# A change to a kernel

A Trainium2 kernel in raw Bass. Each change is traced through the code before it is run; then its result is given, and at the end why.

## The inputs

The reference program's inputs, by name, type and shape:

~~~text
L0_attn_x: float32 [2, 2048, 256]
L0_attn_ln1_w: float32 [256]
L0_attn_ln1_b: float32 [256]
L0_attn_q_w: float32 [64, 256]
L0_attn_q_b: float32 [64]
L0_attn_k_w: float32 [64, 256]
L0_attn_k_b: float32 [64]
L0_attn_v_w: float32 [256, 256]
L0_attn_v_b: float32 [256]
L0_attn_o_w: float32 [256, 256]
L0_attn_o_b: float32 [256]
L0_attn_ln2_w: float32 [256]
L0_attn_ln2_b: float32 [256]
L0_attn_f1_w: float32 [1024, 256]
L0_attn_f1_b: float32 [1024]
L0_attn_f2_w: float32 [256, 1024]
L0_attn_f2_b: float32 [256]
L0_ffn_gate_w: float32 [8, 256]
L0_ffn_w1: float32 [8, 1024, 256]
L0_ffn_b1: float32 [8, 1024]
L0_ffn_w2: float32 [8, 256, 1024]
L0_ffn_b2: float32 [8, 256]
L0_c: float32 [2, 256]
L0_wmod: float32 [256, 1536]
~~~

## The kernel

This version passes the check below. Parts that the changes do not touch are left out, as marked.

~~~python
from contextlib import ExitStack
import numpy as np
import concourse.bass as bass
from concourse import mybir
F32 = mybir.dt.float32
F32R = mybir.dt.float32r
BF16 = mybir.dt.bfloat16
I32 = mybir.dt.int32
U32 = mybir.dt.uint32
ALU = mybir.AluOpType
ACT = mybir.ActivationFunctionType
AX_X = mybir.AxisListType.X
P = 128
LN_EPS = 1e-5
ATTN_EPS = 1e-6
DVE_ROUND = 67
POOL_ROUND = 9
def adaln_moe_program(nc, x, c, wmod, wqk, qk_b, ln1_w, ln1_b, v_w, v_b, o_w, o_b, ln2_w, ln2_b,
                      f1, f1_b, f2, f2_b, gate, w1, b1, w2, b2, out):
    B, N, D = x.shape
    KD = D // P
    H = f1.shape[-1]
    MH = H // P
    E = w1.shape[0]
    T = B * N
    TT = 2
    NT = B * TT
    GB = TT * P
    GW = NT * P
    NG = N // GB
    NF = wqk.shape[-1] // 2
# ... lines 32 to 39 stand in the diff
        def sb(name, shape, dt=F32):
            return ctx.enter_context(nc.sbuf_tensor(name, shape, dt))
        at = {}
        def sb_marked(name, shape, dt=F32):
            t = sb(name, shape, dt)
            at[name] = nc.sbuf_base - int(np.prod(shape[1:])) * 4
            return t
        def sb_over(name, shape, under, off=0):
            return nc.alloc_sbuf_tensor_at(name, shape, F32, offset=at[under] + off)
# ... lines 49 to 54 left out
        up_hi = [sb(f"up_hi{s}", [P, KD, H], F32R) for s in (0, 1)]
        up_lo = [sb_marked(f"up_lo{s}", [P, KD, H], F32R) for s in (0, 1)]
# ... lines 57 to 68 left out
        gb_bc = sb("gb_bc", [P, 2, D])
# ... lines 70 to 74 left out
        b1_cur = sb("b1_cur", [P, MH])
        b2_cur = sb("b2_cur", [P, D])
        ones = sb("ones", [P, P])
        ident = sb("ident", [P, P])
# ... lines 79 to 82 left out
        slot_base = sb("slot_base", [P, E])
        neg_half = sb("neg_half", [P, NT])
        xa = sb("xa", [P, NT, D])
        hob = sb("hob", [P, NT, D])
        xn1 = sb("xn1", [P, NT, D])
        xt1_hi, xt1_lo = (sb(f"xt1_{s}", [P, KD, GW], F32R) for s in ("hi", "lo"))
        xt2_hi = sb_marked("xt2_hi", [P, KD, GW], F32R)
# ... lines 90 to 96 stand in the diff
        val = sb("val", [P, NT, DV])
        state = sb("state", [P, B, DV])
        h2 = sb("h2", [P, NT, D])
        xn2 = sb("xn2", [P, NT, D])
# ... lines 101 to 103 left out
        act_hi = sb_marked("act_hi", [P, MH, GW], F32R)
        act_lo = sb_marked("act_lo", [P, MH, GW], F32R)
        RING = 4
# ... lines 107 to 123 left out
        place = sb("place", [P, NT, E])
        place2 = sb("place2", [P, 2, NT, E])
        pos = sb("pos", [P, 2 * NT])
# ... lines 127 to 151 stand in the diff
        v_raw = x2[:, 0:2, :]
        o_raw = x2[:, 2:4, :]
        wqk_raw = res[:, 0, :].rearrange("p (k n) -> p k n", k=KD)
        wvo_raw = hob[:, 0:2, :]
        rep = sb_over("rep", [P, 8, P], "xt2_hi")
        cvec = sb("cvec", [P, KD, B])
        csig = sb("csig", [P, KD, B])
        TP = [bank("tp0"), bank("tp1")]
        AT = [bank("at0"), bank("at1"), bank("at2")]
        FF = [bank("ff0"), bank("ff1")]
        YP = bank("yp")
        mod_bank = [TP[0], TP[1], FF[0], FF[1], FF[0], FF[1]]
# ... lines 164 to 171 stand in the diff
                s[name] = sem(name)
            return s[name]
        for name in """ld_c ld_mod ld_mod_rest ld_vec ld_attn ld_ffn ld_first ld_rows consts mod_w mod_c silu_e silu_rep mod_mm mod_copied mod_ready
                prep_vec wvo_mm wvo_raw_ready wprep ffn_bias ffn_bias_mm bias_ready first_hi first_set pool_step dve_step
# ... lines 176 to 189 left out
        def alone(eng):
            eng.sem_inc(s["passed"], 1)
        def group_of(src, b, g):
            return src.rearrange("b (g t p) d -> b g p t d", t=TT, p=P)[b, g]
        def bc(ap, shape):
            return ap.broadcast_to(shape)
# ... lines 196 to 204 stand in the diff
            wmod_in = wmod.rearrange("(k p) n -> p k n", p=P)
            sp.dma_start(cvec[:], c).then_inc(s["ld_c"], 16)
# ... lines 207 to 248 left out
            store_x2(NG - 2)
            load_residual(NG - 1)
            store_x2(NG - 1)
            sp.wait_ge(s["h3_ready"], NG)
            sp.wait_ge(s["res_ready"], NG)
# ... lines 254 to 280 stand in the diff
            def product(dst, lhs, rhs, chunks):
                last = None
                for k in range(chunks):
                    lh, ll = lhs(k)
                    rh, rl = rhs(k)
                    pe.matmul(dst, lh, rh, start=(k == 0), stop=False)
# ... lines 287 to 293 stand in the diff
            def mod_products(n, b):
                for k in range(KD):
                    last = pe.matmul(mod_bank[2 * n + b][:], rep[:, B * k + b, :], wmod_raw[:, k, 512 * n:512 * n + 512],
                                     start=(k == 0), stop=(k == KD - 1))
                last.then_inc(s["mod_mm"], 1)
# ... lines 299 to 301 left out
            for k in range(KD):
                for n in range(KD):
                    last = pe.matmul(FF[1][:, D * k:D * k + D], v_raw[:, n, P * k:P * k + P], o_raw[:, n, :],
                                     start=(n == 0), stop=(n == KD - 1))
            last.then_inc(s["wvo_mm"], 1)
            pe.wait_ge(s["ld_vec"], 16 * 5)
            for k in range(KD):
                last = pe.matmul(YP[:, D:D + 1], wqk_raw[:, k, :], vec[:, LN1B.start + k:LN1B.start + k + 1],
# ... lines 310 to 314 left out
            for k in range(KD):
                last = pe.matmul(YP[:, 0:D], rep[:, 6 + k, :], o_raw[:, k, :], start=False, stop=(k == KD - 1))
            last.then_inc(s["wvo_mm"], 1)
# ... lines 318 to 321 left out
            def ffn_bias():
                pe.wait_ge(s["ld_ffn"], 16 * 6)
                for m in range(MH):
                    for k in range(KD):
                        last = pe.matmul(YP[:, F1B.start + m:F1B.start + m + 1], raw_up[:, k, P * m:P * m + P],
                                         vec[:, LN2B.start + k:LN2B.start + k + 1], start=(k == 0), stop=(k == KD - 1))
                last.then_inc(s["ffn_bias_mm"], 1)
            def transpose_group(src, banks, done):
                for k in range(KD):
                    for t in range(NT):
                        last = pe.transpose(banks[k][:, P * t:P * t + P], src[:, t, P * k:P * k + P], ident[:])
                    last.then_inc(s[done], 1)
# ... lines 334 to 345 left out
            def t3(g, A):
# ... lines 347 to 349 left out
                else:
                    pe.wait_ge(s["h2_ready"], NG)
                    pe.wait_ge(s["state_ready"], NG * B)
                transpose_group(h3, TP, "t3_done")
            def queries_keys(a):
                pe.wait_ge(s["t1_hi"], a * KD + KD)
                pe.wait_ge(s["t1_lo"], a * KD + KD)
                product(AT[0][:], lambda k: (wqk_hi[:, k, :], wqk_lo[:, k, :]),
                        lambda k: (xt1_hi[:, k, :], xt1_lo[:, k, :]), KD).then_inc(s["qk_done"], 1)
            def route(g):
                pe.wait_ge(s["t3_copied"], g * KD + KD)
                pe.wait_ge(s["x2_ready"], g * B + B)
                for t in range(NT):
                    for k in range(KD):
                        last = pe.matmul(YP[:, E * t:E * t + E], h3t[:, k, P * t:P * t + P], gate_sb[:, k, :],
                                         start=(k == 0), stop=(k == KD - 1))
                last.then_inc(s["gate_done"], 1)
            def values(a):
                for j in range(2):
                    for t in (2 * j, 2 * j + 1):
                        tok = slice(P * t, P * t + P)
                        last = product(AT[1 + j][:, D * (t % 2):D * (t % 2) + D],
# ... lines 372 to 374 left out
            def ffn_up(f, chunks, first=False):
                for m in chunks:
# ... lines 377 to 381 left out
                    hid = slice(P * m, P * m + P)
# ... lines 383 to 426 left out
            def carry(a, b):
                for t in range(TT):
                    last = pe.matmul(carry_bank[b][:, 0:DV], kt[:, TT * b + t, :], val[:, TT * b + t, :],
                                     start=(t == 0), stop=(t == TT - 1))
                last.then_inc(s["kv_done"], 1)
# ... lines 432 to 499 left out
            with pe.Fori(2, NG - 1) as i:
                iteration(i, True, True, True, True)
            iteration(NG - 1, True, True, True, False)
# ... lines 503 to 550 stand in the diff
            def step(ins):
# ... lines 552 to 558 stand in the diff
            def normed(kind, n, src, dst):
                act.wait_ge(s[SHIFTED[kind]], n + 1)
                for t in range(NT):
                    last = act.activation(dst[:, t, 0:D], src[:, t, 0:D], ACT.Identity, bias=shift[kind][:, t:t + 1],
                                          scale=rstd[kind][:, t:t + 1])
                    if t == TT - 1:
                        last.then_inc(s[NORMED[kind]], 1)
                last.then_inc(s[NORMED[kind]], 1)
# ... lines 567 to 584 left out
            def mod_copies(n):
                for b in range(B):
                    act.wait_ge(s["mod_mm"], 2 * n + b + 1)
                    act.activation(mod[:, b, 2 * n:2 * n + 2, :].rearrange("p j d -> p (j d)"), mod_bank[2 * n + b][:],
                                   ACT.Copy).then_inc(s["mod_copied"], 1)
# ... lines 590 to 593 left out
            def head(hi, banks, done, sem_out, base):
                for k in range(KD):
                    act.wait_ge(s[done], base + k + 1)
                    act.activation(hi[:, k, :], banks[k][:], ACT.Copy).then_inc(s[sem_out], 1)
            def gelu(f, chunks):
                for m in chunks:
                    act.wait_ge(s["ff1_done"], f * MH + m + 1)
                    act.wait_ge(s["act_split"], f * MH + max(0, m - RING + 1))
# ... lines 602 to 604 left out
            def iteration(i, A, F, G, NEXT, first=False):
# ... lines 606 to 610 left out
                if A:
                    act.wait_ge(s["elu_min"], i + 1)
                    act.activation(elu[:], elu[:], ACT.Exp).then_inc(s["elu_exp"], 1)
# ... lines 614 to 646 left out
                if A:
                    act.wait_ge(s["ff1_done"], i * MH)
# ... lines 649 to 656 left out
            iteration(NG - 1, True, True, True, False)
            iteration(NG, False, True, True, False)
            act.wait_ge(s["ld_first"], 32)
            act.activation(up_hi[0][:], first_up[:], ACT.Copy).then_inc(s["first_hi"], 1)
            act.activation(down_hi[0][:], first_down[:], ACT.Copy).then_inc(s["first_hi"], 1)
# ... lines 662 to 709 stand in the diff
            step(V.memset(kz[:], 0.0))
            step(V.memset(val[:, :, D:DV], 1.0))
            step(V.memset(neg_half[:], -0.5))
            step(V.memset(ones_bf[:], 1.0))
            step(V.memset(h3[:, :, META:ROW], 0.0))
# ... lines 715 to 729 left out
            for n, src in enumerate((LN1B, VB)):
                for k in range(KD):
                    V.tensor_scalar(rep[:, 4 + 2 * n + k, :], ones[:], vec[:, src.start + k:src.start + k + 1], None,
                                    ALU.mult).then_inc(s["prep_vec"], 1)
            def norm_stats(kind, n, src):
# ... lines 735 to 742 left out
                V.tensor_scalar(neg_mean[kind][:], mv[kind][:, :, 0], -1.0, None, ALU.mult).then_inc(s[VE[kind]], 1)
                V.tensor_scalar(ve[kind][:], mv[kind][:, :, 1], LN_EPS, None, ALU.add).then_inc(s[VE[kind]], 1)
# ... lines 745 to 758 left out
            def modulate(rows_, n, normed, one_plus, shift_row, done):
# ... lines 760 to 764 left out
                for b in range(B):
                    part = rows_[:, TT * b:TT * b + TT, 0:D]
                    last = V.tensor_tensor(part, part, mod[:, b, shift_row:shift_row + 1, :].broadcast_to([P, TT, D]),
                                           ALU.add)
                last.then_inc(s[done], 1)
            stats_x(0)
            for b in range(B):
                dve.wait_ge(s["mod_mm"], b + 1)
                step(V.tensor_copy(mod[:, b, SA, :], mod_bank[b][:, 0:D]))
                V.tensor_scalar(mod[:, b, CA, :], mod_bank[b][:, D:2 * D], 1.0, None, ALU.add).then_inc(s["mod_ready"], 1)
            def floor_gate(row, scratch, done):
# ... lines 776 to 782 left out
                V.scalar_tensor_tensor(g, g, 0.25, scratch, ALU.max, ALU.mult).then_inc(s[done], 1)
# ... lines 784 to 933 left out
            def iteration(i, A, F, G, NEXT, first=False):
# ... lines 935 to 953 left out
                if first:
                    dve.wait_ge(s["ffn_bias_mm"], 1)
                    V.tensor_tensor(f1b[:], f1b[:], YP[:, F1B], ALU.add).then_inc(s["bias_ready"], 1)
# ... lines 957 to 1011 left out
            with dve.Fori(2, NG - 1) as i:
                base[0] = (i - 2) * DVE_ROUND
                iteration(i, True, True, True, True)
            assert steps[0] - start == DVE_ROUND, steps[0] - start
            base[0] = (NG - 4) * DVE_ROUND
# ... lines 1017 to 1103 stand in the diff
            G_ = nc.gpsimd
            steps = [0]
            base = [0]
            def step(ins):
                steps[0] += 1
# ... lines 1109 to 1115 stand in the diff
            step(G_.memset(below[:], 1.0))
            step(G_.memset(pad_rows[:], 0.0))
            settle()
            step(G_.affine_select(out=ident[:], in_=ident[:], compare_op=ALU.not_equal, fill=1.0, base=0,
# ... lines 1120 to 1123 left out
            step(G_.affine_select(out=below[:], in_=below[:], compare_op=ALU.is_gt, fill=0.0, base=0,
                                  pattern=[[1, P]], channel_multiplier=-1))
            step(G_.iota(expert_id[:], pattern=[[1, E]], base=0, channel_multiplier=0,
                         allow_small_or_imprecise_dtypes=True))
            step(G_.iota(slot_base[:], pattern=[[CAP, E]], base=0, channel_multiplier=0,
# ... lines 1129 to 1135 stand in the diff
            G_.memset(e2[:], 0.0).then_inc(s["pads_ready"], 1)
            pool.drain().then_inc(s["consts"], 1)
            def power(kind, n):
# ... lines 1139 to 1144 left out
            def modulate(dst, one_plus, shift, done):
# ... lines 1146 to 1149 left out
                for b in range(B):
                    part = dst[:, TT * b:TT * b + TT, 0:D]
                    last = G_.tensor_tensor(part, part, mod[:, b, shift:shift + 1, :].broadcast_to([P, TT, D]), ALU.add)
                last.then_inc(s[done], 1)
# ... lines 1154 to 1169 left out
            def residual(a):
# ... lines 1171 to 1178 left out
                G_.tensor_tensor(res[:], res[:], h2[:], ALU.add).then_inc(s["res_ready"], 1)
            def load_up(e):
                G_.dma_start(raw_up[:], w1[e].rearrange("(k p) n -> p k n", p=P)).then_inc(s["up_loaded"], 16)
            def load_down(e):
                G_.dma_start(raw_down[:], w2[e].rearrange("(m p) n -> p m n", p=P)).then_inc(s["down_loaded"], 16)
            def iteration(i, A, F, G, NEXT, first=False):
# ... lines 1185 to 1199 left out
                if G and not F:
                    pool.wait_ge(s["gate_done"], NG)
# ... lines 1202 to 1204 left out
            pool.wait_ge(s["dve_step"], 7)
# ... lines 1206 to 1222 left out
            iteration(NG, False, True, True, False)
            pool.wait_ge(s["act_split"], NG * MH)
            load_down(1)
            iteration(NG + 1, False, False, True, False)
# ... lines 1227 to 1232 stand in the diff
                                      bass.IndirectOffsetOnAxis(ap=skip_u[:, 0:1], axis=0),
                                      pad_rows[:, t, 0:D], None, bounds_check=T - 1, oob_is_err=False,
                                      compute_op=ALU.add).then_inc(s["summed"], 16)
            pool.wait_ge(s["first_set"], 2)
            G_.memset(e2[:], 0.0).then_inc(s["down_ready"], 1)
# ... lines 1238 to 1247 stand in the diff
                        .then_inc(s["down_hi_ready"], 1)
                    pool.wait_ge(s["up_ready"], e + 2)
                    alone(pool)
# ... lines 1251 to 1254 left out
                    G_.tensor_tensor(down_lo[o][:], raw_down[:], down_hi[o][:].bitcast(F32), ALU.subtract) \
                        .then_inc(s["down_ready"], 1)
# ... lines 1257 to 1272 stand in the diff
def kernel(**inputs):
    import concourse.bacc as bacc
# ... lines 1275 to 1313 left out
~~~

## The check

Each version is built for the chip and then run in the instruction-level simulator with its race detector on. The run must end, and the outputs must be finite and agree with the reference within bounds. A version can fail by a data race, a semaphore race, a deadlock, NaN or inf, wrong values, a read of memory that it has not written, or a refusal by the build. The simulator fills memory that was never written with NaN and refuses most reads of bytes that still belong to an earlier tile.

## Change 1, to the kernel above

~~~diff
--- before.py
+++ after.py
@@ -32,8 +32,8 @@
     DV = D + 2
     META = D
     ROW = D + 8
-    TR = 2 * P
-    CAP = T + TR
+    TWO, THREE = 2, 3
+    CAP = T + THREE * P
     assert B == 2 and KD == 2 and MH == 8 and E == 8 and 2 * NF == P and NG >= 4
     slots = nc.dram_tensor("slots", (E * CAP, ROW), F32, kind="Internal").ap()
     with ExitStack() as ctx:
@@ -90,7 +90,7 @@
         xt2_lo = sb("xt2_lo", [P, KD, GW], F32R)
         h3t = raw_up[:, 0, :].rearrange("p (k n) -> p k n", k=KD)
         probs = raw_up[:, 1, 0:2 * 384].rearrange("p (b n) -> p b n", b=B)
-        elu = sb("elu", [P, GW])
+        elu = sb_marked("elu", [P, GW])
         qk = sb("qk", [P, GW])
         kz = sb("kz", [P, GW])
         kt = sb("kt", [P, NT, P])
@@ -127,25 +127,26 @@
         pos_u = sb("pos_u", [P, 2 * NT], U32)
         next_slot = sb("next_slot", [P, E])
         token = sb("token", [P, NT])
-        cnt_f = sb("cnt_f", [P, 3, E])
-        cnt_i = sb("cnt_i", [P, 3, E], I32)
-        table = sb("table", [P, 3, E], I32)
-        rows = hob[:, :, :].rearrange("p t d -> p (t d)")[:, 0:2 * ROW].rearrange("p (t r) -> p t r", t=2)
-        pad_rows = sb("pad_rows", [P, 2, ROW])
+        COUNT, PAIRS, ODD, UNITS, ALL, HALF = range(6)
+        cnt_f = sb("cnt_f", [P, 6, E])
+        cnt_i = sb("cnt_i", [P, 4, E], I32)
+        table = sb("table", [P, 4, E], I32)
+        rows = hob[:, :, :].rearrange("p t d -> p (t d)")[:, 0:THREE * ROW].rearrange("p (t r) -> p t r", t=THREE)
+        pad_rows = sb("pad_rows", [P, THREE, ROW])
         skip_u = sb("skip_u", [P, 1], U32)
-        meta = sb("meta", [P, 2, 8])
+        meta = sb("meta", [P, THREE, 8])
         cur_e = sb("cur_e", [P, 1])
-        is_e = sb("is_e", [P, 2, 2])
-        w_two = sb("w_two", [P, 2, 2])
-        w_row = sb("w_row", [P, 2])
-        tok_u = sb("tok_u", [P, 2], U32)
-        g_row = xn2[:, 0:2, :]
-        y = xn1[:, 0:2, :]
-        r_ring = h2[:, :, :].rearrange("p t d -> p (t d)").rearrange("p (r n) -> p r n", n=TR)
-        r_hi = act_hi[:, :, 0:TR]
-        r_lo = act_lo[:, :, 0:TR]
-        rt_hi = xt1_hi[:, :, 0:TR]
-        rt_lo = xt1_lo[:, :, 0:TR]
+        is_e = sb("is_e", [P, THREE, 2])
+        w_two = sb("w_two", [P, THREE, 2])
+        w_row = sb("w_row", [P, THREE])
+        tok_u = sb("tok_u", [P, THREE], U32)
+        g_row = xn2[:, 0:THREE, :]
+        y = xn1[:, 0:THREE, :]
+        r_ring = sb_over("r_ring", [P, RING, THREE * P], "elu")
+        r_hi = act_hi[:, :, 0:THREE * P]
+        r_lo = act_lo[:, :, 0:THREE * P]
+        rt_hi = xt1_hi[:, :, 0:THREE * P]
+        rt_lo = xt1_lo[:, :, 0:THREE * P]
         wmod_raw = sb_over("wmod_raw", [P, KD, 6 * D], "act_lo")
         first_up = sb_over("first_up", [P, KD, H], "up_lo0")
         first_down = sb_over("first_down", [P, MH, D], "down_lo0")
@@ -164,8 +165,8 @@
         F1B = slice(D + 8, D + 8 + MH)
         down_bank = [FF[0], FF[1], AT[0], YP]
         carry_bank = [TP[1], YP]
-        up_bank = [FF[0], FF[1], AT[0], AT[1]]
-        y_bank = [YP, AT[2]]
+        up_bank = {TWO: [FF[0], FF[1], AT[0], AT[1]], THREE: [FF[0], FF[1], AT[0]]}
+        y_bank = [YP, AT[2], AT[1]]
         s = {}
         def S(name):
             if name not in s:
@@ -196,9 +197,20 @@
         def flat(ap):
             return ap
         def pad(eng, e):
-            n = eng.value_load(table[0:1, 0, e:e + 1], min_val=0, max_val=T)
-            eng.dma_start(slots[bass.ds(n + e * CAP, TR), :].rearrange("(s p) r -> p s r", p=P),
+            n = eng.value_load(table[0:1, COUNT, e:e + 1], min_val=0, max_val=T)
+            eng.dma_start(slots[bass.ds(n + e * CAP, THREE * P), :].rearrange("(s p) r -> p s r", p=P),
                           pad_rows[:]).then_inc(s["padded"], 16)
+        def expert(eng, e):
+            pairs = eng.value_load(table[0:1, PAIRS, bass.ds(e, 1)], min_val=0, max_val=T // (TWO * P))
+            odd = eng.value_load(table[0:1, ODD, bass.ds(e, 1)], min_val=0, max_val=1)
+            units = eng.value_load(table[0:1, UNITS, bass.ds(e, 1)], min_val=2, max_val=2 + 2 * T // P + 3 * E)
+            return pairs, odd, units
+        def tiles_of(eng, pairs, odd, units, tile):
+            with eng.If(pairs > 0):
+                with eng.Fori(0, pairs) as i:
+                    tile(units + i * TWO, TWO, i)
+            with eng.If(odd > 0):
+                tile(units + pairs * TWO, THREE, pairs)
         block = ctx.enter_context(nc.Block())
         @block.sync
         def _(sp):
@@ -254,27 +266,27 @@
             for e in range(E):
                 sp.dma_start(b2_all[:, e // 4, e % 4, :], b2[e].partition_broadcast(P)).then_inc(s["b2_loaded"], 16)
             sp.wait_ge(s["table_ready"], 1)
-            sp.wait_ge(s["pads_ready"], 3)
+            sp.wait_ge(s["pads_ready"], 4)
             for e in range(E // 2):
                 pad(sp, e)
             sp.wait_ge(s["padded"], 16 * E)
             sp.wait_ge(s["scattered"], 16 * 2 * NT * NG)
             sp.wait_ge(s["x2_stored"], 16 * B * NG)
+            def load_rows(e, u, width, i):
+                sp.wait_ge(s["rt_done"], u)
+                sp.wait_ge(s["meta_read"], u)
+                for t in range(width):
+                    sp.dma_start(rows[:, t, :], slots[bass.ds(e * CAP + i * (TWO * P) + t * P, P), :]) \
+                        .then_inc(s["rows_loaded"], 16)
+                alone(sp)
             with sp.Fori(0, E) as e:
-                tiles = sp.value_load(table[0:1, 1, bass.ds(e, 1)], min_val=1, max_val=T // TR)
-                first = sp.value_load(table[0:1, 2, bass.ds(e, 1)], min_val=1, max_val=2 * T // TR + E)
-                with sp.Fori(0, tiles) as i:
-                    sp.wait_ge(s["rt_done"], first + i)
-                    sp.wait_ge(s["meta_read"], first + i)
-                    sp.dma_start(rows, slots[bass.ds(e * CAP + i * TR, TR), :].rearrange("(s p) r -> p s r", p=P)) \
-                        .then_inc(s["rows_loaded"], 16)
-            tiles = sp.value_load(table[0:1, 1, E - 1:E], min_val=1, max_val=T // TR)
-            first = sp.value_load(table[0:1, 2, E - 1:E], min_val=1, max_val=2 * T // TR + E)
-            sp.wait_ge(s["rt_done"], first + tiles)
-            sp.wait_ge(s["meta_read"], first + tiles)
-            sp.dma_start(rows, slots[0:TR, :].rearrange("(s p) r -> p s r", p=P)).then_inc(s["rows_loaded"], 16)
-            sp.wait_ge(s["summed"], (first + tiles) * 32)
-            sp.wait_ge(s["rows_loaded"], (first + tiles) * 16 + 16)
+                pairs, odd, units = expert(sp, e)
+                tiles_of(sp, pairs, odd, units, lambda u, width, i: load_rows(e, u, width, i))
+            pairs, odd, units = expert(sp, E - 1)
+            end = units + pairs * TWO + odd * THREE
+            load_rows(0, end, TWO, 0)
+            sp.wait_ge(s["summed"], end * 16)
+            sp.wait_ge(s["rows_loaded"], end * 16 + 32)
             alone(sp)
         @block.tensor
         def _(pe):
@@ -287,7 +299,7 @@
                     pe.matmul(dst, lh, rl, start=False, stop=False)
                     last = pe.matmul(dst, ll, rh, start=False, stop=(k == chunks - 1))
                 return last
-            for name, per_tile in (("rt_done", 1), ("l1_done", MH), ("l2_done", 2)):
+            for name, per_tile in (("rt_done", TWO), ("l1_done", TWO * MH), ("l2_done", TWO)):
                 pe.sem_inc(s[name], per_tile)
             pe.wait_ge(s["ld_mod"], 16)
             pe.wait_ge(s["silu_rep"], KD * B)
@@ -503,48 +515,60 @@
             iteration(NG, False, True, True, False)
             iteration(NG + 1, False, False, True, False)
             pe.drain().then_inc(s["phase1_over"], 1)
-            def rows_back(g):
-                pe.wait_ge(s["rows_loaded"], g * 16 + 16)
-                pe.wait_ge(s["rt_lo_done"], g)
+            def rows_back(u):
+                pe.wait_ge(s["rows_loaded"], u * 16 + TWO * 16)
+                pe.wait_ge(s["rt_lo_done"], u)
                 for k in range(KD):
-                    for t in range(2):
-                        last = pe.transpose(TP[0][:, TR * k + P * t:TR * k + P * t + P], rows[:, t, P * k:P * k + P], ident[:])
+                    for t in range(TWO):
+                        last = pe.transpose(TP[0][:, P * (TWO * k + t):P * (TWO * k + t) + P],
+                                            rows[:, t, P * k:P * k + P], ident[:])
+                last.then_inc(s["rt_done"], TWO)
+            def third_back(u):
+                pe.wait_ge(s["rows_loaded"], u * 16 + THREE * 16)
+                pe.wait_ge(s["rt_lo_done"], u)
+                for k in range(KD):
+                    last = pe.transpose(TP[1][:, P * k:P * k + P], rows[:, TWO, P * k:P * k + P], ident[:])
                 last.then_inc(s["rt_done"], 1)
-            def expert_up(g, w):
-                pe.wait_ge(s["rt_hi_done"], g + 1)
-                pe.wait_ge(s["rt_lo_done"], g + 1)
+            def expert_up(u, width, w):
+                pe.wait_ge(s["rt_hi_done"], u + width)
+                pe.wait_ge(s["rt_lo_done"], u + width)
+                banks = up_bank[width]
                 for m in range(MH):
-                    pe.wait_ge(s["relu_done"], g * MH + max(0, m - 3))
+                    pe.wait_ge(s["relu_done"], u * MH + width * max(0, m - len(banks) + 1))
+                    if m == len(up_bank[THREE]):
+                        pe.wait_ge(s["y_ready"], u)
                     hid = slice(P * m, P * m + P)
-                    product(up_bank[m % 4][:, 0:TR], lambda k: (up_hi[w][:, k, hid], up_lo[w][:, k, hid]),
-                            lambda k: (rt_hi[:, k, :], rt_lo[:, k, :]), KD).then_inc(s["l1_done"], 1)
-            def expert_down(g, w):
-                pe.wait_ge(s["y_ready"], g * 2)
-                for t in range(2):
+                    product(banks[m % len(banks)][:, 0:P * width], lambda k: (up_hi[w][:, k, hid], up_lo[w][:, k, hid]),
+                            lambda k: (rt_hi[:, k, 0:P * width], rt_lo[:, k, 0:P * width]), KD) \
+                        .then_inc(s["l1_done"], width)
+            def expert_down(u, width, w):
+                pe.wait_ge(s["y_ready"], u)
+                for t in range(width):
                     for m in range(MH):
                         if t == 0:
-                            pe.wait_ge(s["r_split"], g * MH + m + 1)
+                            pe.wait_ge(s["r_split"], u * MH + width * (m + 1))
                         dst = y_bank[t][:, 0:D]
                         row = slice(P * t, P * t + P)
                         pe.matmul(dst, r_hi[:, m, row], down_hi[w][:, m, :], start=(m == 0), stop=False)
                         pe.matmul(dst, r_hi[:, m, row], down_lo[w][:, m, :], start=False, stop=False)
                         last = pe.matmul(dst, r_lo[:, m, row], down_hi[w][:, m, :], start=False, stop=(m == MH - 1))
                     last.then_inc(s["l2_done"], 1)
+            def expert_tile(u, width, w):
+                if width == THREE:
+                    third_back(u)
+                expert_up(u, width, w)
+                rows_back(u + width)
+                expert_down(u, width, w)
             pe.wait_ge(s["table_ready"], 1)
             pe.wait_ge(s["phase1_over"], 5)
-            rows_back(1)
+            rows_back(TWO)
             with pe.Fori(0, E // 2) as pair:
                 for w in (0, 1):
-                    tiles = pe.value_load(table[0:1, 1, bass.ds(pair * 2 + w, 1)], min_val=1, max_val=T // TR)
-                    first = pe.value_load(table[0:1, 2, bass.ds(pair * 2 + w, 1)], min_val=1, max_val=2 * T // TR + E)
+                    pairs, odd, units = expert(pe, pair * 2 + w)
                     pe.wait_ge(s["up_ready"], pair * 2 + w + 1)
                     pe.wait_ge(s["down_ready"], pair * 2 + w + 1)
                     alone(pe)
-                    with pe.Fori(0, tiles) as i:
-                        g = first + i
-                        expert_up(g, w)
-                        rows_back(g + 1)
-                        last = expert_down(g, w)
+                    tiles_of(pe, pairs, odd, units, lambda u, width, i: expert_tile(u, width, w))
         @block.scalar
         def _(act):
             steps = [0]
@@ -552,7 +576,7 @@
                 steps[0] += 1
                 ins.then_inc(s["act_step"], 1)
                 act.wait_ge(s["act_step"], steps[0])
-            for name, per_tile in (("rt_hi_done", 1), ("relu_done", MH)):
+            for name, per_tile in (("rt_hi_done", TWO), ("relu_done", TWO * MH)):
                 act.sem_inc(s[name], per_tile)
             act.wait_ge(s["ld_c"], 16)
             act.activation(csig[:], cvec[:], ACT.Exp, scale=-1.0).then_inc(s["silu_e"], 1)
@@ -662,48 +686,54 @@
             iteration(NG + 1, False, False, True, False)
             act.drain().then_inc(s["phase1_over"], 1)
             act.wait_ge(s["table_ready"], 1)
-            act.wait_ge(s["pads_ready"], 3)
+            act.wait_ge(s["pads_ready"], 4)
             for e in range(E // 2, E):
                 pad(act, e)
             act.wait_ge(s["phase1_over"], 5)
-            def rows_head(g):
-                act.wait_ge(s["rt_done"], g + 1)
-                act.activation(rt_hi, TP[0][:].rearrange("p (k n) -> p k n", k=KD), ACT.Copy) \
-                    .then_inc(s["rt_hi_done"], 1)
-            rows_head(1)
+            def rows_head(u):
+                act.wait_ge(s["rt_done"], u + TWO)
+                act.activation(rt_hi[:, :, 0:TWO * P], TP[0][:].rearrange("p (k n) -> p k n", k=KD), ACT.Copy) \
+                    .then_inc(s["rt_hi_done"], TWO)
+            def expert_tile(u, width):
+                if width == THREE:
+                    act.wait_ge(s["rt_done"], u + THREE)
+                    act.activation(rt_hi[:, :, TWO * P:THREE * P], TP[1][:, 0:KD * P].rearrange("p (k n) -> p k n", k=KD),
+                                   ACT.Copy).then_inc(s["rt_hi_done"], 1)
+                act.wait_ge(s["l2_done"], u)
+                banks = up_bank[width]
+                for m in range(MH):
+                    src = banks[m % len(banks)][:, 0:P * width]
+                    act.wait_ge(s["l1_done"], u * MH + width * (m + 1))
+                    act.wait_ge(s["r_split"], u * MH + width * max(0, m - RING + 1))
+                    act.activation(r_ring[:, m % RING, 0:P * width], src, ACT.Relu, bias=b1_cur[:, m:m + 1])
+                    act.activation(r_hi[:, m, 0:P * width], src, ACT.Relu, bias=b1_cur[:, m:m + 1]) \
+                        .then_inc(s["relu_done"], width)
+                rows_head(u + width)
+            rows_head(TWO)
             with act.Fori(0, E // 2) as pair:
                 for w in (0, 1):
                     e = pair * 2 + w
-                    tiles = act.value_load(table[0:1, 1, bass.ds(e, 1)], min_val=1, max_val=T // TR)
-                    first = act.value_load(table[0:1, 2, bass.ds(e, 1)], min_val=1, max_val=2 * T // TR + E)
+                    pairs, odd, units = expert(act, e)
                     act.wait_ge(s["up_loaded"], e * 16 + 16)
                     act.activation(up_hi[1 - w][:], raw_up[:], ACT.Copy).then_inc(s["up_hi_ready"], 1)
-                    act.wait_ge(s["relu_done"], first * MH)
+                    act.wait_ge(s["relu_done"], units * MH)
                     act.activation(b1_cur[:], b1_all[:, bass.ds(e, 1), :].rearrange("p e m -> p (e m)"), ACT.Copy) \
                         .then_inc(s["act_step"], 1)
                     act.wait_ge(s["act_step"], e + 1)
-                    with act.Fori(0, tiles) as i:
-                        g = first + i
-                        act.wait_ge(s["l2_done"], g * 2)
-                        for m in range(MH):
-                            act.wait_ge(s["l1_done"], g * MH + m + 1)
-                            act.wait_ge(s["r_split"], g * MH + max(0, m - RING + 1))
-                            act.activation(r_ring[:, m % RING, :], up_bank[m % 4][:, 0:TR], ACT.Relu,
-                                           bias=b1_cur[:, m:m + 1])
-                            act.activation(r_hi[:, m, :], up_bank[m % 4][:, 0:TR], ACT.Relu, bias=b1_cur[:, m:m + 1]) \
-                                .then_inc(s["relu_done"], 1)
-                        rows_head(g + 1)
+                    alone(act)
+                    tiles_of(act, pairs, odd, units, lambda u, width, i: expert_tile(u, width))
         @block.vector
         def _(dve):
             steps = [0]
             base = [0]
-            def step(ins):
-                steps[0] += 1
-                ins.then_inc(s["dve_step"], 1)
+            def step(ins, n=1):
+                steps[0] += n
+                ins.then_inc(s["dve_step"], n)
             def settle():
                 dve.wait_ge(s["dve_step"], base[0] + steps[0])
             V = nc.vector
-            for name, per_tile in (("meta_read", 1), ("r_split", MH), ("rt_lo_done", 1), ("y_ready", 2), ("up_ready", 1)):
+            for name, per_tile in (("meta_read", TWO), ("r_split", TWO * MH), ("rt_lo_done", TWO), ("y_ready", TWO),
+                                   ("up_ready", 1)):
                 dve.sem_inc(s[name], per_tile)
             V.memset(ones[:], 1.0).then_inc(s["mod_c"], 1)
             step(V.memset(state[:], 0.0))
@@ -1017,87 +1047,104 @@
             iteration(NG - 1, True, True, True, False)
             iteration(NG, False, True, True, False)
             iteration(NG + 1, False, False, True, False)
-            step(V.tensor_tensor(cnt_f[:, 0, :], next_slot[:], slot_base[:], ALU.subtract))
-            settle()
-            step(V.tensor_scalar(cnt_f[:, 1, :], cnt_f[:, 0, :], float(TR - 1), None, ALU.add))
-            settle()
-            step(V.tensor_copy(cnt_i[:, 0:2, :], cnt_f[:, 0:2, :]))
-            settle()
-            step(V.tensor_single_scalar(cnt_i[:, 2, :], cnt_i[:, 1, :], TR.bit_length() - 1, ALU.logical_shift_right))
-            settle()
-            step(V.tensor_copy(cnt_f[:, 1, :], cnt_i[:, 2, :]))
-            settle()
-            step(V.tensor_scalar(cnt_f[:, 1, :], cnt_f[:, 1, :], 1.0, None, ALU.max))
-            step(V.memset(cnt_f[:, 2, 0:1], 1.0))
-            settle()
+            step(V.tensor_tensor(cnt_f[:, COUNT, :], next_slot[:], slot_base[:], ALU.subtract))
+            settle()
+            step(V.tensor_scalar(cnt_f[:, ALL, :], cnt_f[:, COUNT, :], float(P - 1), None, ALU.add))
+            settle()
+            step(V.tensor_copy(cnt_i[:, 0, :], cnt_f[:, ALL, :]))
+            settle()
+            step(V.tensor_single_scalar(cnt_i[:, 1, :], cnt_i[:, 0, :], P.bit_length() - 1, ALU.logical_shift_right))
+            settle()
+            step(V.tensor_copy(cnt_f[:, ALL, :], cnt_i[:, 1, :]))
+            settle()
+            step(V.tensor_scalar(cnt_f[:, ALL, :], cnt_f[:, ALL, :], float(TWO), None, ALU.max))
+            settle()
+            step(V.tensor_copy(cnt_i[:, 2, :], cnt_f[:, ALL, :]))
+            settle()
+            step(V.tensor_single_scalar(cnt_i[:, 3, :], cnt_i[:, 2, :], 1, ALU.logical_shift_right))
+            settle()
+            step(V.tensor_copy(cnt_f[:, HALF, :], cnt_i[:, 3, :]))
+            step(V.memset(cnt_f[:, UNITS, 0:1], float(TWO)))
+            settle()
+            step(V.tensor_scalar(cnt_f[:, PAIRS, :], cnt_f[:, HALF, :], -2.0, None, ALU.mult))
+            settle()
+            step(V.tensor_tensor(cnt_f[:, ODD, :], cnt_f[:, ALL, :], cnt_f[:, PAIRS, :], ALU.add))
+            settle()
+            step(V.tensor_tensor(cnt_f[:, PAIRS, :], cnt_f[:, HALF, :], cnt_f[:, ODD, :], ALU.subtract))
             for e in range(1, E):
-                step(V.tensor_tensor(cnt_f[:, 2, e:e + 1], cnt_f[:, 2, e - 1:e], cnt_f[:, 1, e - 1:e], ALU.add))
-                settle()
-            V.tensor_copy(table[:], cnt_f[:]).then_inc(s["table_ready"], 1)
+                step(V.tensor_tensor(cnt_f[:, UNITS, e:e + 1], cnt_f[:, UNITS, e - 1:e], cnt_f[:, ALL, e - 1:e], ALU.add))
+                settle()
+            V.tensor_copy(table[:], cnt_f[:, 0:4, :]).then_inc(s["table_ready"], 1)
             step(V.memset(cur_e[:], -1.0))
             settle()
             dve.drain().then_inc(s["phase1_over"], 1)
             dve.wait_ge(s["table_ready"], 1)
             dve.wait_ge(s["phase1_over"], 5)
             dve.wait_ge(s["b2_loaded"], 16 * E)
-            def rows_rest(g):
-                dve.wait_ge(s["rt_hi_done"], g + 1)
-                V.tensor_tensor(rt_lo, TP[0][:].rearrange("p (k n) -> p k n", k=KD), rt_hi.bitcast(F32),
-                                ALU.subtract).then_inc(s["rt_lo_done"], 1)
-            def take_meta(g):
-                dve.wait_ge(s["rows_loaded"], g * 16 + 16)
-                V.tensor_copy(meta[:], rows[:, :, META:ROW]).then_inc(s["meta_read"], 1)
-            take_meta(1)
-            rows_rest(1)
+            def rows_rest(u):
+                dve.wait_ge(s["rt_hi_done"], u + TWO)
+                V.tensor_tensor(rt_lo[:, :, 0:TWO * P], TP[0][:].rearrange("p (k n) -> p k n", k=KD),
+                                rt_hi[:, :, 0:TWO * P].bitcast(F32), ALU.subtract).then_inc(s["rt_lo_done"], TWO)
+            def take_meta(u):
+                dve.wait_ge(s["rows_loaded"], u * 16 + TWO * 16)
+                V.tensor_copy(meta[:, 0:TWO, :], rows[:, 0:TWO, META:ROW]).then_inc(s["meta_read"], TWO)
+            def expert_tile(e, u, width):
+                base[0] = (NG - 4) * DVE_ROUND + e * HEAD + (u - TWO) * UNIT
+                before = steps[0]
+                if width == THREE:
+                    dve.wait_ge(s["rt_hi_done"], u + THREE)
+                    V.tensor_tensor(rt_lo[:, :, TWO * P:THREE * P], TP[1][:, 0:KD * P].rearrange("p (k n) -> p k n", k=KD),
+                                    rt_hi[:, :, TWO * P:THREE * P].bitcast(F32), ALU.subtract) \
+                        .then_inc(s["rt_lo_done"], 1)
+                    dve.wait_ge(s["rows_loaded"], u * 16 + THREE * 16)
+                    V.tensor_copy(meta[:, TWO, :], rows[:, TWO, META:ROW]).then_inc(s["meta_read"], 1)
+                for m in range(MH):
+                    dve.wait_ge(s["relu_done"], u * MH + width * (m + 1))
+                    V.tensor_tensor(r_lo[:, m, 0:P * width], r_ring[:, m % RING, 0:P * width],
+                                    r_hi[:, m, 0:P * width].bitcast(F32), ALU.subtract).then_inc(s["r_split"], width)
+                dve.wait_ge(s["summed"], u * 16)
+                dve.wait_ge(s["meta_read"], u + width)
+                step(V.tensor_scalar(is_e[:, 0:width], meta[:, 0:width, 0:2], cur_e[:, 0:1], None, ALU.is_equal), width - 1)
+                settle()
+                step(V.tensor_tensor(w_two[:, 0:width], is_e[:, 0:width], meta[:, 0:width, 2:4], ALU.mult), width - 1)
+                settle()
+                step(V.tensor_reduce(w_row[:, 0:width], w_two[:, 0:width], AX_X, ALU.add))
+                step(V.tensor_copy(tok_u[:, 0:width], meta[:, 0:width, 4]))
+                for t in range(width):
+                    step(V.scalar_tensor_tensor(g_row[:, t, :], gb_bc[:, 1, :], meta[:, t, 5:6],
+                                                gb_bc[:, 0, :], ALU.mult, ALU.add))
+                rows_rest(u + width)
+                settle()
+                take_meta(u + width)
+                for t in range(width):
+                    dve.wait_ge(s["l2_done"], u + t + 1)
+                    step(V.tensor_tensor(y[:, t, :], y_bank[t][:, 0:D], b2_cur[:], ALU.add))
+                    settle()
+                    V.scalar_tensor_tensor(y[:, t, :], y[:, t, :], w_row[:, t:t + 1], g_row[:, t, :],
+                                           ALU.mult, ALU.mult).then_inc(s["y_ready"], 1)
+                assert steps[0] - before == width * UNIT, steps[0] - before
+                steps[0] = before
+            take_meta(TWO)
+            rows_rest(TWO)
             done_before = steps[0]
-            HEAD, TILE = 2, 8
+            HEAD, UNIT = 2, 4
             with dve.Fori(0, E // 2) as pair:
                 for w in (0, 1):
                     e = pair * 2 + w
-                    tiles = dve.value_load(table[0:1, 1, bass.ds(e, 1)], min_val=1, max_val=T // TR)
-                    first = dve.value_load(table[0:1, 2, bass.ds(e, 1)], min_val=1, max_val=2 * T // TR + E)
+                    pairs, odd, units = expert(dve, e)
                     dve.wait_ge(s["up_hi_ready"], e + 1)
                     V.tensor_tensor(up_lo[1 - w][:], raw_up[:], up_hi[1 - w][:].bitcast(F32), ALU.subtract) \
                         .then_inc(s["up_ready"], 1)
-                    base[0] = (NG - 4) * DVE_ROUND + e * HEAD + (first - 1) * TILE
+                    base[0] = (NG - 4) * DVE_ROUND + e * HEAD + (units - TWO) * UNIT
                     before = steps[0]
-                    dve.wait_ge(s["y_ready"], first * 2)
+                    dve.wait_ge(s["y_ready"], units)
                     step(V.tensor_copy(b2_cur[:], mod[:, bass.ds(e // 4, 1), bass.ds(e % 4, 1), :]
                                        .rearrange("p b j d -> p (b j d)")))
                     step(V.tensor_scalar(cur_e[:], cur_e[:], 1.0, None, ALU.add))
                     settle()
                     alone(dve)
                     assert steps[0] - before == HEAD
-                    with dve.Fori(0, tiles) as i:
-                        g = first + i
-                        base[0] = (NG - 4) * DVE_ROUND + e * HEAD + (g - 1) * TILE
-                        before = steps[0]
-                        for m in range(MH):
-                            dve.wait_ge(s["relu_done"], g * MH + m + 1)
-                            V.tensor_tensor(r_lo[:, m, :], r_ring[:, m % RING, :], r_hi[:, m, :].bitcast(F32),
-                                            ALU.subtract).then_inc(s["r_split"], 1)
-                        dve.wait_ge(s["summed"], g * 32)
-                        dve.wait_ge(s["meta_read"], g + 1)
-                        step(V.tensor_scalar(is_e[:], meta[:, :, 0:2], cur_e[:, 0:1], None, ALU.is_equal))
-                        settle()
-                        step(V.tensor_tensor(w_two[:], is_e[:], meta[:, :, 2:4], ALU.mult))
-                        settle()
-                        step(V.tensor_reduce(w_row[:], w_two[:], AX_X, ALU.add))
-                        step(V.tensor_copy(tok_u[:], meta[:, :, 4]))
-                        for t in range(2):
-                            step(V.scalar_tensor_tensor(g_row[:, t, :], gb_bc[:, 1, :], meta[:, t, 5:6],
-                                                        gb_bc[:, 0, :], ALU.mult, ALU.add))
-                        rows_rest(g + 1)
-                        settle()
-                        take_meta(g + 1)
-                        for t in range(2):
-                            dve.wait_ge(s["l2_done"], g * 2 + t + 1)
-                            step(V.tensor_tensor(y[:, t, :], y_bank[t][:, 0:D], b2_cur[:], ALU.add))
-                            settle()
-                            V.scalar_tensor_tensor(y[:, t, :], y[:, t, :], w_row[:, t:t + 1], g_row[:, t, :],
-                                                   ALU.mult, ALU.mult).then_inc(s["y_ready"], 1)
-                        assert steps[0] - before == TILE, steps[0] - before
-                        steps[0] = before
+                    tiles_of(dve, pairs, odd, units, lambda u, width, i: expert_tile(e, u, width))
                     steps[0] = done_before
         @block.gpsimd
         def _(pool):
@@ -1109,7 +1156,7 @@
                 ins.then_inc(s["pool_step"], 1)
             def settle():
                 pool.wait_ge(s["pool_step"], base[0] + steps[0])
-            pool.sem_inc(s["rows_loaded"], 16)
+            pool.sem_inc(s["rows_loaded"], TWO * 16)
             for t in (ident,):
                 step(G_.memset(t[:], 0.0))
             step(G_.memset(causal[:], 1.0))
@@ -1129,7 +1176,7 @@
                          allow_small_or_imprecise_dtypes=True))
             step(G_.iota(token[:].rearrange("p (b t) -> p b t", b=B), pattern=[[N, B], [P, TT]], base=0,
                          channel_multiplier=1, allow_small_or_imprecise_dtypes=True))
-            for t in range(2):
+            for t in range(THREE):
                 G_.memset(pad_rows[:, t, META + 4:META + 5], float(T)).then_inc(s["pads_ready"], 1)
             step(G_.iota(skip_u[:], pattern=[[0, 1]], base=T, channel_multiplier=0))
             settle()
@@ -1227,6 +1274,14 @@
             pool.drain().then_inc(s["phase1_over"], 2)
             pool.wait_ge(s["phase1_over"], 5)
             pool.wait_ge(s["table_ready"], 1)
+            def sum_rows(u, width):
+                for t in range(width):
+                    pool.wait_ge(s["y_ready"], u + t + 1)
+                    alone(pool)
+                    G_.indirect_dma_start(out.rearrange("b n d -> (b n) d"),
+                                          bass.IndirectOffsetOnAxis(ap=tok_u[:, t:t + 1], axis=0),
+                                          y[:, t, :], None, bounds_check=T - 1, oob_is_err=False,
+                                          compute_op=ALU.add).then_inc(s["summed"], 16)
             pool.wait_ge(s["x2_stored"], 16 * B * NG)
             for t in range(2):
                 G_.indirect_dma_start(out.rearrange("b n d -> (b n) d"),
@@ -1238,10 +1293,9 @@
             with pool.Fori(0, E // 2) as pair:
                 for w in (0, 1):
                     e = pair * 2 + w
-                    tiles = pool.value_load(table[0:1, 1, bass.ds(e, 1)], min_val=1, max_val=T // TR)
-                    first = pool.value_load(table[0:1, 2, bass.ds(e, 1)], min_val=1, max_val=2 * T // TR + E)
+                    pairs, odd, units = expert(pool, e)
                     pool.wait_ge(s["down_loaded"], e * 16 + 16)
-                    pool.wait_ge(s["l2_done"], first * 2)
+                    pool.wait_ge(s["l2_done"], units)
                     alone(pool)
                     o = 1 - w
                     G_.tensor_copy(down_hi[o][:, 0:MH // 2, :], raw_down[:, 0:MH // 2, :]) \
@@ -1257,16 +1311,9 @@
                     pool.wait_ge(s["down_ready"], e + 2)
                     alone(pool)
                     load_down((e + 2) % E)
-                    pool.wait_ge(s["summed"], first * 32)
+                    pool.wait_ge(s["summed"], units * 16)
                     alone(pool)
-                    with pool.Fori(0, tiles) as i:
-                        for t in range(2):
-                            pool.wait_ge(s["y_ready"], (first + i) * 2 + t + 1)
-                            alone(pool)
-                            G_.indirect_dma_start(out.rearrange("b n d -> (b n) d"),
-                                                  bass.IndirectOffsetOnAxis(ap=tok_u[:, t:t + 1], axis=0),
-                                                  y[:, t, :], None, bounds_check=T - 1, oob_is_err=False,
-                                                  compute_op=ALU.add).then_inc(s["summed"], 16)
+                    tiles_of(pool, pairs, odd, units, lambda u, width, i: sum_rows(u, width))
             pool.wait_ge(s["up_loaded"], 16 * (E + 1))
             pool.wait_ge(s["down_loaded"], 16 * (E + 1))
 OUT_SHAPE = (2, 2048, 256)
~~~

### Trace

1. The hunks, in order.
 - CAP becomes T + 384. `elu` is marked.
 - Count tables grow to COUNT, PAIRS, ODD, UNITS, ALL, HALF. `rows`, `pad_rows`, `meta`, `y` and the `r_*`/`rt_*` views grow to three tiles. `r_ring` moves over `elu`.
 - `up_bank` depends on width, and `y_bank` gains AT[1].
 - `pad` writes 384 rows. `expert` and `tiles_of` are new.
 - SP: `load_rows` issues one DMA per 128 rows on `rows_loaded`.
 - PE: `rows_back`, `third_back` (TP[1]), and up/down by width.
 - ACT, DVE and Pool: the same unit counting for `rt_hi_done`, `relu_done`, `r_split`, `meta_read`, `y_ready` and `summed`.
 - DVE builds a new table. `pads_ready` goes from 3 to 4.

2. Space and views. `r_ring` takes 4*384*4 = 6144 bytes from `elu`. `elu`, `qk` and `kz` are adjacent at 512*4 = 2048 bytes each, so 6144 in all, an exact fit. PE, ACT, DVE and Pool pass `phase1_over` 5 before phase 2 uses it. `rows` needs 3*264 = 792 of the 1024 floats of `hob`. Named growth is little more than 1 KiB. This closes.

3. Pads. Three column memsets and the `e2` memset give `pads_ready` 4, and both `pad` issuers wait for 4. With count n, tiles cover at most max(256, n+127) rows, and the pad covers n to n+383. Maximum n is 4096, ending at 4480 = CAP. No unwritten row is read.

4. Table by hand.
 - Count 1000: 1127 >> 7 = 8, HALF 4, ODD 8-8 = 0, PAIRS 4.
 - Count 1100: 1227 >> 7 = 9, HALF 4, ODD 1, PAIRS 3; 3*2+3 = 9.
 - Count 0: ALL 2, PAIRS 1, ODD 0.
 - UNITS starts at 2 and adds ALL.
 Each dependent operation has a `settle()`, and PAIRS is settled by the loop's first `settle()`. The copy to `table` takes rows 0 to 3. Load bounds are 16, 1 and 90, and the largest values fit. Width three occurs whenever the tile count is odd, three or more.

5. DVE step counting. Width 2: 1+1+1+1+2+2 = 8 = 2*UNIT. Width 3: 2+2+1+1+3+3 = 12 = 3*UNIT. The base uses (u-2)*4, so it agrees after mixed tiles. `HEAD, UNIT` are assigned before `expert_tile` is called. Both assertions hold.

6. PSUM banks. Could a pair tile's up product in AT[1] meet a read of the former triple's third output? At m == 3, `pe.wait_ge(s["y_ready"], u)` requires all earlier DVE reads of y. In a triple, up uses FF0, FF1 and AT0 with `relu_done` u*8 + 3*max(0, m-2). At m = 3 that is one chunk, the former user of FF0. Output t = 2 in AT[1] follows all eight up products, which waited for `relu_done` u*8, thus after previous ACT reads of AT[1]. 384 fp32 fit a bank. This closes.

7. `rt_hi`/`rt_lo` and TP. For a triple at u, ACT waits `rt_done` u+3, writes the third columns, and DVE follows at `rt_hi_done` u+3. `expert_up` waits both at u+3. The following `rows_back(u+3)` writes TP[0] after that, so the old readers are finished. `rows_head(u+3)` waits for `rt_done` u+5, posted behind the up products. TP[1] is rewritten by a later triple, after `rt_lo_done` u. No open access here.

8. Ring, y and tokens. `r_ring` slot m%4 waits `r_split` u*8 + width*max(0, m-3), correct for both widths. `summed` starts with two DMAs, 32 = 2*16, and DVE waits u*16 before touching `tok_u`, `g_row` or `y`. Pool waits u+t+1 on `y_ready`, posted after each row tile. This closes.

9. `rows_loaded` for a pair. Pool seeds 32. At u = 2 SP sends two DMAs, and the total goes 32 to 64. `rows_back(2)` waits 2*16+32 = 64, and nothing else is outstanding: the next load waits `rt_done` 4 and `meta_read` 4. Both transfers must be complete. Sound.

10. `rows_loaded` for a triple, example u = 8 with the count at 128. SP passes `rt_done` 8 and `meta_read` 8, then runs:
 `for t in range(width): sp.dma_start(rows[:, t, :], ...).then_inc(s["rows_loaded"], 16)`
 with width 3 and no wait between. The final value is 176. The previous PE tile runs `rows_back(8)`, whose `pe.wait_ge(s["rows_loaded"], u * 16 + TWO * 16)` asks for 160. DVE `take_meta(8)` asks for 160 too. Which increments make 160? Any 32 of the 48.

11. Does something order DMA t = 2 after t = 0 and 1? Its only guards are `rt_done` 8 and `meta_read` 8, before all three. They share SP's queue. The Trainium skill's DMA page says completion is not FIFO per issuing engine, and that two DMAs in flight on one semaphore let a wait pass by a later DMA's early completions. So t = 0 complete and early increments of t = 2 can help satisfy 160 with t = 1 still writing `rows[:, 1, :]`, which PE transposes and DVE copies. The later wait at 176 in `third_back` guards only the transposes of the third part and comes after PE's read of the first two. The question stays open and becomes a fault.

12. Does the passing code give a counterexample? Its row load had one DMA per wait. Setup loads are split into `ld_mod`, `ld_mod_rest`, `ld_first` and so on, consistent with waits on whole groups. Printed lines show nothing that makes an intermediate count on one semaphore safe.

13. End of SP. `load_rows(0, end, TWO, 0)` sends two, the final wait is end*16+32, and `summed` end*16 equals all sums. Totals balance, so no hang is seen.

14. Weighing. Slots, banks, rings and counts agree; the one fault is the intermediate wait on `rows_loaded` in a three-wide tile. The wait can be met by different DMA increments, which is a semaphore race; the accompanying data race on `rows[:, 1, :]` follows from it. It needs an expert with an odd tile count, likely among eight experts. The forecast is a semaphore race, with the remaining doubt being whether the detector treats DMAs of one queue as completing in order.

Verdict before the run: it fails with a semaphore race (chance of passing: 18 in 100).

### Result

The version failed with a semaphore race.

~~~text
SemaphoreRace: PE (I-1769) waits for semaphore $176 rows_loaded >= 192, which can be met by SP (I-341) (incremented it to 176), SP (I-348) (incremented it to 192) and also by SP (I-348) (incremented it to 192), SP (I-355) (incremented it to 208): on hardware the wait may pass after either.
~~~

## Trying a fix

Steps 10 and 11 found this fault. The message's `rows_loaded >= 192` is the wait `u * 16 + TWO * 16` at u = 10. SP's I-341, I-348 and I-355 are the three row loads, reaching 176, 192 and 208, so the last two can meet the wait without I-341. The third load has to follow the first two.

~~~diff
--- before.py
+++ after.py
@@ -277,4 +277,6 @@
                 sp.wait_ge(s["meta_read"], u)
                 for t in range(width):
+                    if t == TWO:
+                        sp.wait_ge(s["rows_loaded"], u * 16 + TWO * 16)
                     sp.dma_start(rows[:, t, :], slots[bass.ds(e * CAP + i * (TWO * P) + t * P, P), :]) \
                         .then_inc(s["rows_loaded"], 16)
~~~

The third load is now issued only after all 32 increments of the first two, so the waits of `rows_back` and `take_meta` can count no others. The next load still waits for `rt_done` and `meta_read`, which follow the full count of 48. Totals stay the same, and the new wait depends only on SP's own issued loads, so no deadlock arises. The remaining risk is a second fault in the three-wide path, which the early stop may have hidden. Chance of passing: 83 in 100.

The patched version passed the check.

The pass, not run on a chip, bears out that the partial count was the fault and that the three-wide path hid no second one that the check sees. The patch cures it. It gives up the overlap of the third load with the first two; a separate semaphore for the third would keep that. The forecast's "depends only on SP's own issued loads" is false: Pool's `pool.sem_inc(s["rows_loaded"], TWO * 16)` supplies 32.

## Why change 1 failed

The deciding rule: where a wait counts DMA increments, an increment that it did not count is safe only when it is ordered after the wait or after the increments counted. The Trainium skill's DMA page rules out completion in issue order. The failing kernel could give a chip stale rows or metadata (not run). The earlier kernel loaded each tile with one DMA, waited for `g * 16 + 16`, and held the next load behind `rt_done` and `meta_read`.

The trace in hindsight. Steps 10 and 11 decided it and hold: three DMAs share `rows_loaded`, with a wait that any two can meet. Step 11 chose t = 0 and t = 2, while the message's alternative is t = 1 and t = 2; both meet the wait.

The result settles step 14's doubt: the detector does not take DMAs of one SP queue as completing in order. The accompanying race on `rows` was not reported; the patched version removes its cause. Step 12 leaned on setup loads whose lines are partly left out, but the verdict did not need it.

To carry over. When one load is split into several DMAs on one semaphore, check every wait for a partial count: it is sound only if each DMA beyond that count is ordered after the wait, or after the increments that the wait counts.
